# A change to a kernel

A Trainium2 kernel in Tile for eight cores. Each change is traced through the code before it is run; then its result is given, and at the end why.

## The inputs

From the reference program:

~~~python
kernel_name = 'mk_adaln_d1_jaxref_r8_fa9763'
~~~

The reference program's inputs, by name, type and shape, before any split over the cores:

~~~text
L0_attn_x: bfloat16 [1, 2048, 128]
L0_attn_w_qkv: bfloat16 [128, 16, 192]
L0_attn_b_qkv: bfloat16 [16, 192]
L0_attn_w_out: bfloat16 [16, 64, 128]
L0_attn_b_out: bfloat16 [128]
L0_ffn_Wg: bfloat16 [128, 8]
L0_ffn_bg: bfloat16 [8]
L0_ffn_W1: bfloat16 [8, 128, 512]
L0_ffn_b1: bfloat16 [8, 512]
L0_ffn_W2: bfloat16 [8, 512, 128]
L0_ffn_b2: bfloat16 [8, 128]
L0_c: bfloat16 [1, 128]
L0_wmod: bfloat16 [128, 768]
~~~

## The kernel

This version passes the check below. Parts that the changes do not touch are left out, as marked.

~~~python
import contextlib
import math
import ml_dtypes
import numpy as np
import concourse.bass as bass
import concourse.tile as tile
from concourse import mybir
F32 = mybir.dt.float32
BF16 = mybir.dt.bfloat16
ALU = mybir.AluOpType
ACTF = mybir.ActivationFunctionType
AX = mybir.AxisListType
PSUM = bass.MemoryType.PSUM
S, D, H, DH = 2048, 128, 16, 64
E, HF = 8, 512
NCH = 4
SCALE = 1.0 / math.sqrt(192.0)
RC_MIN, RC_MAX = 1e-25, 1e10
GRAM_MAX = 7.0 ** 4
BIAS_MAX = 9.0
GROUP = [list(range(8))]
def input_shard_spec():
    return {}
def _bf(a):
    return np.asarray(a, dtype=np.float32).astype(ml_dtypes.bfloat16)
def _rope_tables():
    inv = 1.0 / 10000.0 ** (np.arange(0, DH, 2, dtype=np.float32) / DH)
    fr = np.arange(S, dtype=np.float32)[:, None] * inv[None, :]
    cos, sin = np.cos(fr).T, np.sin(fr).T
    c = np.concatenate([cos] * 4, 0)
    s = np.concatenate([-sin, sin] * 2, 0)
    return np.stack([c, s], 0)
def _slope8(h):
    return 8.0 * 2.0 ** (-0.5 * (h + 1))
def _split3(a):
    a = np.asarray(a, dtype=np.float64)
    out = []
    for _ in range(3):
        t = a.astype(np.float32).astype(ml_dtypes.bfloat16)
        out.append(t.astype(np.float64))
        a = a - out[-1]
    return out
def _pos_table():
    pos = np.arange(S, dtype=np.float64)
    out = np.ones((8, 2, 6, 2, S))
    for r in range(8):
        for a in range(2):
            for i, t in enumerate(_split3(pos * _slope8(r + 8 * a) / SCALE)):
                out[r, a, i, 0] = t
                out[r, a, 3 + i, 1] = -t
    return out
def _mask_table():
    i = np.arange(128)
    q = i.reshape(16, 8).T.reshape(-1)
    keep = i[:, None] <= q[None, :]
    return np.stack([np.where(keep, 0.0, -60000.0), keep], 1)
LAT = {
    ("PE", "ACT"): 230, ("PE", "DVE"): 230, ("PE", "PE"): 0, ("ACT", "ACT"): 143, ("DVE", "DVE"): 127,
}
PRIORITY = [
    -12.89, -146.52, 4.89, -11.64, -8.05, -17.27, -7.47, -73.43, 32.17, 4.34, 213.41, 10.81, -31.9, 19.42,
    39.75, 53.52, 204.54, 36.48, 15.39, -76.71, 29.07, -15.46, -23.33, 216.47, -49.02, -24.47, 0.43, -28.97,
    -41.98, -10.82, -43.66, -37.92, -12.12, -36.67, -7.03, 79.63, -33.33, -35.63, -168.37, 30.96, -62.71,
    16.1, 4.77, -33.04, -59.03, 80.87, -27.17, -28.32, 207.3, -67.62, -45.64, 9.91, -41.03, -71.67, 34.32,
    21.84, -29, -24.13, -26.91, 31.13, 67.76, -21.23, 16.21, 15.39, 205.66, 38.14, 0.44, 19.17, 38.38, 29.73,
    36.01, 209.5, 50.74, 217.02, 195.66, -26.07, 212.86, 60.26, -6.52, 217.22, 48.53, 16.23, -26.1, -6.72,
    -28.6, -43.18, -64.19, 68.59, 65.65, -13.1, 218.65, 227.25, 33.69, 33.63, -41.74, -17.18, -1.27, 9.29,
    -6.8, 217.22, 90.15, 61.81, 22.53, -56.02, 21.94, -6.44, 12.13, -16.96, 33.85, 40.26, 14.35, -10.79, 2.44,
    -21.49, -19.75, 211.47, 194.41, -33.83, 15.95, -7.69, -26.02, 24.12, -27.28, 212.87, 19.86, -11.48, 14.44,
    -16.19, -7.13, 224.51, -8.16, -146.71, 0.12, -23.38, -168.29, -36.29, -15.24, 33.24, 49.72, -146.61, 2.4,
    52.21, 4.57, -13.57, 14.76, 28.54, 3.7, 29.7, 14.85, 8.8, 15.92, 33.6, 19.14, 39.43, -21.39, 14.51,
    209.63, 220.21, 4.78, 31.58, 209.01, 74.15, 86.24, 4.9, -8.5, 246.22, 15.49, -1.79, -38.67, -65.91, 15.8,
    60.78, 22.53, -15.05, -35.76, 1.23, 6.57, -31.98, -22.42, 51.63, 72.9, 14.67, -8.78, -10.4, -31.05, 10.79,
    222.03, -56.8, -31.6, -1.94, -25.96, 70.73, 197.36, -42.05, -28.72, 15.12, 34.34, -65.98, 11.51, 8.28,
    -6.61, 0.97, -5.92, -11.57, 70.32, 216.49, 30.55, 9.19, -23.23, 9.19, -41.39, 4.01, 33.75, 38.24, 33.51,
    -21.72, 11.36, -140.1, -51.06, 195.64, 18.12, 29.04, 30.93, -16.53, -43.75, 222.29, -10.81, 30.71,
    -142.81, 232.23, 29.45, -77.21, -23.23, 38.1, 249.73, 15.41, 197.46, -77.16, 5.69, 19.93, 213.92, 213.8,
    220.27, 7.47, -16.89, -2.93, 12.98, 20.63, -27.26, -9.23, -50.41, -39.28, 1.13, -1.55, -46.98, -27.92,
    -17.12, 15.27, 39.54, 7.63, 31.16, -36.38, -46.61, 42.85, -2.65, 31.42, -49.71, -18.25, -15.06, 234.16,
    30.15, -12, -57.01, 51.12, 34.74, -5.93, -42.1, -15.3, -38.48, 225.24, 1.74, 48.23, 77.43, -29.96, 31.61,
    -1.42, -4.53, -162.34, 9.75, -4.32, 31.57, 32.38, -44.66, 42.31, -61.95, -146.52, 223.98, 216.95, -21.52,
    -56.92, -29.58, -11.01, 49.99, 243.07, 216.51, 217.52, 22.95, -29.55, -36.2, 198.16, -7.17, -20.39, 30.24,
    38.8, 76.23, 46.67, 7.24, 38.14, 207.44, 22.76, -19.09, -37.74, 31.53, -12.44, -20.9, 29.47, -19.17,
    -0.29, 4.03, 31.49, 79.27, -19.3, 39.37, 222.45, -33.31, 221.94, 58.81, -21.49, -78.42, 9.73, 43.52, -7.7,
    33.99, 228.47, 1000, 1000, 1000, 1000, 1000, 1000, 1000, 1000, 1000, 1000, 1000, 1000, 1000, 1000, 1000,
    1000, 1000, 1000, 1000, 1000, 1000, 1000, 1000, 1000, 1000, 1000, 1000, 1000, 1000, 1000, 1000, 1000,
    1000, 1000, 1000, 1000, 1000, 1000, 1000, 1000, 1000, 1000, 1000, 1000, 1000, 1000, 1000, 1000, 1000,
    1000, 1000, 1000, 1000, 1000, 1000, 1000, 1000, 1000, 1000, 1000, 1000, 1000, 1000, 1000, 1000, 1000,
    222.96, 217.63, -65.9,
]
WAYS = (
    "000000000000000100000000001000002000010120202000011000020110000000010000000110000000020000"
    "000000000000000000000000000000000000000000010000000000000000000000000000000000000000000020"
    "000200000000000000000000000000000000000000000000000202002220000000000000000000000000001000"
    "000020002000200020000000200000000000000000010000000000020002000200000002000000000000000000"
    "00000000000000000000000000000000000000000000000000000"
)
class Op:
    def __init__(self, eng, cost, fn, deps, key, uses):
        self.eng, self.cost, self.fn, self.key = eng, cost, fn, key
        self.deps = [d for d in deps if d is not None]
        self.uses = list(uses)
        self.fin = None
        self.alt = None
        self.late_cost = None
        self.real = None
        self.absent = False
        self.chain = None
class Slot:
    def __init__(self, ring, make):
        self.ring, self.make, self.idx, self.users, self.tile = ring, make, None, [], None
    def get(self):
        if self.tile is None:
            self.tile = self.make()
        return self.tile
class Ring:
    def __init__(self, bufs):
        self.bufs, self.order = bufs, []
    def new(self, make):
        return Slot(self, make)
class Plan:
    def __init__(self):
        self.ops = []
        self.free = {}
    def op(self, eng, cost, fn, deps=(), key=0.0, uses=()):
        o = Op(eng, cost, fn, deps, key, uses)
        for u in o.uses:
            u.users.append(o)
        self.ops.append(o)
        return o
    def rank(self, keys, ways):
        for o, k, w in zip(self.ops, keys, ways, strict=True):
            o.key = k
            if o.alt and w != "0":
                eng = list(o.alt)[int(w) - 1]
                o.alt = {eng: o.alt[eng]}
    def _after(self, d, eng):
        return d.fin + LAT.get((d.eng, eng), 150 if d.eng != eng else 60)
    def _start(self, o):
# ... lines 140 to 155 left out
    def issue(self, slack=120, slow=0.4):
        left = list(self.ops)
        while any(o.key < 1000 for o in left):
            best = {}
            for o in left:
                if o.alt:
                    ways = []
                    for eng, cost in o.alt.items():
                        o.eng = eng
                        t = self._start(o)
                        if t is not None:
                            ways.append((t + cost, t, eng, cost))
                    if not ways:
                        continue
                    _, t, o.eng, o.cost = min(ways)
                    if o.real:
                        o.cost = o.real[o.eng]
                else:
                    t = self._start(o)
                    if o.late_cost is not None and t is not None:
                        cost = o.late_cost()
                        if cost is None:
                            o.fin = max(d.fin for d in o.deps) - 1000
                            o.absent = True
                            break
                        o.cost = cost
                if t is not None:
                    best.setdefault(o.eng, []).append((t, o))
            if o.absent:
                left.remove(o)
                continue
            pick = None
            for eng, cand in best.items():
                t0 = min(t for t, _ in cand)
                wait = max(slack, min(slow * min(o.cost for t, o in cand if t == t0), 300))
                t, o = min(((t, o) for t, o in cand if t <= t0 + wait), key=lambda a: (a[1].key, a[0]))
                if pick is None or t < pick[0]:
                    pick = (t, o)
            t, o = pick
            for u in o.uses:
                if u.idx is None:
                    u.idx = len(u.ring.order)
                    u.ring.order.append(u)
            o.fin = t + o.cost
            self.free[o.eng] = o.fin
            if o.chain is not None:
                o.chain.append(o)
            left.remove(o)
            o.fn()
        self.ops = []
def _act(n):
    return 52 + 0.832 * n
def _dvp(n):
    return 130 + 1.04 * n
def kernel(tc, ins, outs):
# ... lines 211 to 223 left out
    ET = mybir.EngineType
# ... lines 225 to 230 left out
    ):
        ps_s = scores_stack.enter_context(tc.psum_pool(name="ps_s", bufs=2))
        hidden = []
        def hidden_pool():
            if not hidden:
                scores_stack.close()
                hidden.append(hidden_stack.enter_context(tc.psum_pool(name="ps_h", bufs=3)))
            return hidden[0]
        cT = cst.tile([128, 1], BF16, name="cT")
        wm = cst.tile([128, 768], BF16, name="wm")
        ident = cst.tile([128, 128], BF16, name="ident")
        x0 = cst.tile([128, 4, 128], BF16, name="x0")
        xl = cst.tile([128, 2, 128], BF16, name="xl")
        xo = cst.tile([128, 2, 128], BF16, name="xo")
        wq = cst.tile([128, 2, 192], BF16, name="wq")
        brow = cst.tile([1, 2, 192], BF16, name="brow")
        rope = [cst.tile([128, 2, 512], BF16, name=f"rope{c}") for c in range(NCH)]
        cm = cst.tile([128, 2, 128], BF16, name="cm")
        sel = cst.tile([128, 8, 128], BF16, name="sel")
        wo = cst.tile([128, 8, 128], BF16, name="wo")
        bo_bc = cst.tile([128, 128], BF16, name="bo_bc")
        b1c = cst.tile([128, E, 4], BF16, name="b1c")
        b2t = cst.tile([8, 128], BF16, name="b2t")
        wg = cst.tile([128, 8], BF16, name="wg")
        bgr = cst.tile([128, 8], BF16, name="bgr")
        w1 = [cst.tile([128, 4, HF], BF16, name=f"w1_{i}") for i in range(2)]
        w2 = [cst.tile([128, 4, 4, 128], BF16, name=f"w2_{i}") for i in range(2)]
        kq = [cst.tile([128, 2, S], BF16, name=f"kq{h}") for h in range(2)]
        pad = [slice(64, 128), slice(0, 64)]
        own = [slice(0, 64), slice(64, 128)]
        va = [cst.tile([128, 4, 2, 65], BF16, name=f"va{c}") for c in range(NCH)]
        b2g = cst.tile([128, 128], BF16, name="b2g")
        cr = cst.tile([128, 128], BF16, name="cr")
        half = cst.tile([128, 2], BF16, name="half")
        eps = cst.tile([128, 1], F32, name="eps")
        ones = cst.tile([128, 128], BF16, name="ones")
        def load_rope(c):
            return nc.sync.dma_start(
                out=rope[c][:], in_=rope_d[:, :, 512 * c : 512 * (c + 1)].rearrange("s p t -> p s t")
            )
# ... lines 271 to 303 left out
        def late_loads(after):
            tc.add_manual_dep(
# ... lines 306 to 323 left out
        a2a_in = [cst.tile([128, 8, 128], BF16, name=f"a2a_in{i}") for i in range(2)]
        a2a_out = [cst.tile([128, 8, 128], BF16, name=f"a2a_out{i}") for i in range(2)]
        fin_in = [cst.tile([128, 130 - 2 * i], BF16, name=f"fin_in{i}") for i in range(2)]
        fin_out = [cst.tile([128, 8, 130 - 2 * i], BF16, name=f"fin_out{i}") for i in range(2)]
        h_in = cst.tile([128, 2, 128], BF16, name="h_in")
        hT0 = cst.tile([128, 512], BF16, name="hT0")
        hT = cst.tile([128, 2, 8, 128], BF16, name="hT")
        def spread(dst, src, pattern):
            with tc.collective(replica_groups=GROUP, shared_outs=[dst[:]], sems=1) as cc:
                (recv,) = cc.sems
                inc = cc.remote_dma_broadcast_einops(dst[:], src[:], remote_sem=recv, **pattern)
                cc.wait_inc(recv, inc, acquire=[dst[:]])
        GATHER = dict(repeat="R p f -> S p R f")
        SWAP = dict(rearrange="R p S f -> S p R f")
        with tc.manual_schedule(engines={ET.PE, ET.Activation, ET.DVE, ET.SP, ET.Pool}):
# ... lines 339 to 352 left out
            sc = cst.tile([128, 1], F32, name="sc")
            sil = cst.tile([128, 1], BF16, name="sil")
            st = cst.tile([128, 6, 6], F32, name="st")
            mv = cst.tile([128, 6, 2], F32, name="mv")
            rs = cst.tile([128, 6], F32, name="rs")
            nm = cst.tile([128, 6], F32, name="nm")
            xh = cst.tile([128, 6, 128], BF16, name="xh")
            modc = cst.tile([128, 4], F32, name="modc")
# ... lines 361 to 369 left out
            wide = ps_s.tile([128, 8, 128], F32, name="wide", tag="sp")
            def warm(n):
                for _ in range(n):
                    nc.tensor.matmul(wide[:, 0, :], ident[:], ident[:], start=True, stop=True)
            warm(14)
            pm = ps_w.tile([128, 8], F32, name="pm", tag="w")
# ... lines 376 to 390 left out
            wrot = cst.tile([128, 2, 2, 64], BF16, name="wrot")
            wq4 = wq[:].rearrange("d h (s f) -> d s h f", s=3)
            wpk = cst.tile([128, 3, 2, 64], BF16, name="wpk")
            nc.gpsimd.tensor_copy(wpk[:], wq4)
            bpk = cst.tile([1, 5, 2, 64], BF16, name="bpk")
# ... lines 396 to 417 left out
            pt4 = ps_s.tile([128, 512], BF16, name="pt4", tag="sp")
            ptl = ps_av.tile([128, 2, 128], BF16, name="ptl", tag="av0")
            pbc = ps_w.tile([128, 8], F32, name="pbc", tag="w")
# ... lines 421 to 438 left out
            bcol = cst.tile([128, 5], F32, name="bcol")
# ... lines 440 to 447 left out
            gate = cst.tile([128, 2, 128], F32, name="gate")
            def new_w(shape, dt, name):
                return rs_w.new(lambda: ps_w.tile(shape, dt, name=name, tag="w"))
            def new_s(name):
                return rs_s.new(lambda: ps_s.tile([128, 8, 128], F32, name=name, tag="sp"))
            loaded = {}
            def prep(c, key, by_act, on_pool):
                h = (
                    hT0[:] if c == 0 else
                    hT[:, c // 2, 4 * (c % 2) : 4 * (c % 2) + 4, :].rearrange("p a b -> p (a b)")
                )
                src = [] if c == 0 else [got_h]
                done, evs = {}, {}
                for s in (1, 0):
                    halves = []
                    for i in range(2):
                        w = (wpk, wrot)[i][:, s, :, :].rearrange("d h f -> d (h f)")
                        p = new_w([128, 512], F32, "p")
                        def project(p=p, w=w, s=s, i=i):
                            inst = nc.tensor.matmul(p.get()[:], w, h, start=True, stop=True)
                            if (c, s, i) == (1, 1, 0):
                                late_loads(inst)
                        mm = plan.op("PE", 264, project, src, key, [p])
                        if (c, s, i) == (1, 1, 0):
                            t = mm
                            for name, wait in (
                                ("rope", 3300), ("small", 2600), ("w1_0", 1500), ("w2_0", 1600),
                                ("w1_1", 1600), ("w2_1", 1500),
                            ):
                                t = loaded[name] = plan.op("X", wait, lambda: None, [t], key)
                        t = cst.tile([128, 512], BF16, name=f"t{c}_{s}_{i}")
                        bias = bcol[:, 3 * i + s : 3 * i + s + 1]
                        tab = rope[c][:, i, :]
                        def evac(t=t, p=p, b=bias, tab=tab, me=(s, i)):
                            if evs[me].eng == "ACT":
                                nc.scalar.activation(t[:], p.get()[:], ACTF.Identity, bias=b)
                            else:
                                nc.vector.scalar_tensor_tensor(
                                    t[:], p.get()[:], b, tab, op0=ALU.add, op1=ALU.mult
                                )
                        def turn(t=t, tab=tab, me=(s, i)):
                            if evs[me].eng == "ACT":
                                nc.vector.tensor_tensor(t[:], t[:], tab, op=ALU.mult)
                        ev = evs[(s, i)] = plan.op(
                            "DVE", 663, evac, [mm, loaded["rope"] if c == 3 else None], key, [p])
                        ev.alt = {"ACT": 571} if by_act == 1 else {"ACT": 571, "DVE": 663} if by_act else {"DVE": 663}
                        ev = plan.op("DVE", 335, turn, [ev], key)
                        ev.late_cost = lambda me=(s, i): 335 if evs[me].eng == "ACT" else 0
                        halves.append((t, ev))
                    (t0, e0), (t1, e1) = halves
                    for a in range(2):
                        def add(a=a, s=s, t0=t0, t1=t1):
                            (nc.gpsimd if done[(s, a)].eng == "Pool" else nc.vector).tensor_tensor(
                                kq[a][own[a], 1 - s, 512 * c : 512 * c + 512],
                                t0[own[a], :], t1[own[a], :], op=ALU.add,
                            )
# ... lines 504 to 509 left out
                def vproj():
                    for t in range(4):
                        nc.tensor.matmul(
                            pv.get()[:, t, :, :].rearrange("p h f -> p (h f)"),
                            h[:, 128 * t : 128 * t + 128],
                            wpk[:, 2, :, :].rearrange("d h f -> d (h f)"), start=True, stop=True,
                        )
                mm = plan.op("PE", 270, vproj, src, key + 0.5, [pv])
                def vout():
                    if done["v"].eng == "ACT":
                        nc.scalar.copy(va[c][:, :, :, 0:64], pv.get()[:])
                    else:
                        nc.vector.tensor_copy(va[c][:, :, :, 0:64], pv.get()[:])
                done["v"] = plan.op("ACT", 478, vout, [mm], key + 0.5, [pv])
                done["v"].alt = {"ACT": 478, "DVE": 598} if by_act else {"DVE": 598}
                return done
            def runs(group):
                res, i = [], 0
                while i < len(group):
                    h, kt, qt = group[i]
                    n = 1
                    while (
                        i + n < len(group)
                        and group[i + n] == (h, kt, qt + n)
                        and (i + n) % 4 != 0
                    ):
                        n += 1
                    res.append((i, h, kt, qt, n))
                    i += n
                return res
# ... lines 540 to 558 left out
            rcs = cst.tile([128, 8, 4], F32, name="rcs")
            safe = cst.tile([128, 34], F32, name="safe")
            nc.gpsimd.memset(safe[:], 1.0)
            sane = []
            def bounds():
                kb = 16
                wn = cst.tile([128, 2, 64], BF16, name="wn")
                sab = cst.tile([128, 1], BF16, name="sab")
                gm = cst.tile([128, 128], BF16, name="gm")
                nc.gpsimd.memset(gm[:], 0.0)
                g2 = cst.tile([128, 128], F32, name="g2")
                part = cst.tile([128, 2], F32, name="part")
                partb = cst.tile([128, 2], BF16, name="partb")
                up_ = cst.tile([128, 1], F32, name="up_")
                op = plan.op
                a = op("Pool", 580, lambda: nc.gpsimd.tensor_scalar(
                    wn[:], wpk[:, 0:2, 0, :], modc[:, 1:2], None, op0=ALU.mult), [], kb)
                wu = cst.tile([128, 2, 64], BF16, name="wu")
                bu = cst.tile([1, 2, 64], BF16, name="bu")
                def pack():
                    nc.gpsimd.tensor_copy(wu[:], wpk[:, 0:2, 0, :])
                    nc.gpsimd.tensor_copy(bu[:], bpk[:, 0:2, 0, :])
                    nc.gpsimd.tensor_copy(sab[:], modc[:, 0:1])
                b = op("Pool", 600, pack, [], kb)
                pw_ = new_w([128, 132], F32, "pw_")
                def gram():
                    w = wn[:].rearrange("d s f -> d (s f)")
                    nc.tensor.matmul(pw_.get()[:, 0:128], w, w, start=True, stop=True)
                    nc.tensor.matmul(
                        pw_.get()[:, 128:129], wu[:].rearrange("d s f -> d (s f)"), sab[:], start=True, stop=False)
                    nc.tensor.matmul(
                        pw_.get()[:, 128:129], bu[:].rearrange("d s f -> d (s f)"), ones[0:1, 0:1], start=False, stop=True)
                a = op("PE", 150, gram, [a, b], kb, [pw_])
                def diag():
                    for i in range(2):
                        nc.vector.tensor_copy(gm[own[i], own[i]], pw_.get()[own[i], own[i]])
                    nc.vector.tensor_copy(up_[:], pw_.get()[:, 128:129])
                a = op("DVE", 400, diag, [a], kb, [pw_])
                px_ = new_w([128, 128], F32, "px_")
                b = op("PE", 70, lambda: nc.tensor.matmul(
                    px_.get()[:], gm[:], gm[:], start=True, stop=True), [a], kb, [px_])
                def squares():
                    nc.scalar.activation(g2[:], px_.get()[:], ACTF.Square, accum_out=part[:, 0:1])
                b = op("ACT", 158, squares, [b], kb, [px_])
                def scaled():
                    nc.vector.tensor_scalar(partb[:, 0:1], part[:, 0:1], 1.0 / GRAM_MAX, None, op0=ALU.mult)
                    nc.vector.scalar_tensor_tensor(
                        partb[:, 1:2], up_[:], 1.0 / BIAS_MAX, up_[:], op0=ALU.mult, op1=ALU.mult)
                b = op("DVE", 150, scaled, [b], kb)
                py_ = new_w([2, 2], F32, "py_")
                b = op("PE", 70, lambda: nc.tensor.matmul(
                    py_.get()[:], partb[:], half[:], start=True, stop=True), [b], kb, [py_])
                return op("DVE", 75, lambda: nc.vector.tensor_scalar(
                    safe[0:2, 32:34], py_.get()[:], 1.0, None, op0=ALU.is_le), [b], kb, [py_])
            def attend(c):
                av = [
                    rs_av[hh].new(lambda hh=hh: ps_av.tile(
# ... lines 616 to 623 left out
                for gi, group in enumerate(groups[c]):
                    g = gstart[c] + gi
                    sp = new_s("sp")
                    n = len(group)
                    P = rs_p.new(lambda: cst.tile([128, 8, 128], BF16, name="P", tag="P", bufs=10))
                    deps = []
                    for a, kt, qt in group:
                        deps += [made[c][(0, a)], made[kt // 4][(1, a)]]
                    def score(group=group, sp=sp):
                        opened = set()
                        near = [o for o, u in enumerate(group) if u[0] == 0 and u[1] == u[2]]
                        if near:
                            assert near[0] // 4 == near[-1] // 4
                            opened.add(near[0] // 4)
                            nc.tensor.matmul(
                                sp.get()[:, near[0] : near[-1] + 1, :], ident[:],
                                cm[:, 0:1, :].broadcast_to([128, len(near), 128]),
                                start=True, stop=False, skip_group_check=True,
                            )
                        for o, a, kt, qt, n in runs(group):
                            nc.tensor.matmul(
                                sp.get()[:, o : o + n, :].rearrange("k t (s p) -> k t s p", s=8),
                                kq[a][:, 0, 128 * kt : 128 * kt + 128],
                                kq[a][:, 1, 128 * qt : 128 * (qt + n)].rearrange(
                                    "d (t p s) -> d t s p", p=16, s=8),
                                start=o // 4 not in opened, stop=True, skip_group_check=True,
                            )
                    nd = sum(1 for u in group if u[0] == 0 and u[1] == u[2])
                    so = plan.op("PE", 66 * (n + nd), score, deps, g, [sp])
                    ex = plan.op(
                        "ACT", _act(128 * n),
                        lambda sp=sp, P=P, n=n: nc.scalar.activation(
                            P.get()[:, 0:n, :], sp.get()[:, 0:n, :], ACTF.Exp, scale=SCALE
                        ), [so], g, [sp, P],
                    )
                    ready = [ex]
                    exps.append(ex)
                    far = [o for o, u in enumerate(group) if u[0] == 1 and u[1] == u[2]]
                    if far:
                        def mask(P=P, far=far, g=g):
                            t = P.get()[:, far[0] : far[-1] + 1, :]
                            (nc.gpsimd if masks[g].eng == "Pool" else nc.vector).tensor_tensor(
                                t, t, cm[:, 1:2, :].broadcast_to([128, len(far), 128]), op=ALU.mult
                            )
                        masks[g] = plan.op("DVE", 335, mask, [ex], g, [P])
                        masks[g].alt = {"DVE": 75 + 65 * len(far), "Pool": 1110}
                        ready.append(masks[g])
                    for hh in range(2):
                        part = [
                            (o, u) for o, u in enumerate(group) if (u[2] - 4 * c) // 2 == hh
                        ]
                        if not part:
                            continue
                        deps = list(ready) + last[hh][-1:]
                        deps += [made[u[1] // 4]["v"] for _, u in part]
                        def value(part=part, hh=hh, P=P, c=c):
                            for o, (a, kt, qt) in part:
                                total[(a, qt)] -= 1
                                nc.tensor.matmul(
                                    av[hh].get()[:, qt % 2, a, :],
                                    P.get()[:, o, :], va[kt // 4][:, kt % 4, a, :],
                                    start=first[hh], stop=total[(a, qt)] == 0, skip_group_check=True,
                                )
                                first[hh] = False
# ... lines 688 to 692 left out
                for hh in range(2):
                    rc = rcs[:, 2 * c + hh, :].rearrange("p (a b) -> p a b", a=2)
                    on = cst.tile([128, 2, 2, 64], BF16, name=f"on{c}_{hh}")
# ... lines 696 to 708 left out
                    def trans(hh=hh, on=on):
                        v = pt2.get()[:].rearrange("d (t q) -> d t q", t=4)
                        for j in range(2):
                            t = 2 * hh + j
                            nc.tensor.transpose(
                                v[:, t, :],
                                on[:, j, :, :].rearrange("p h f -> p (h f)"), ident[:],
                            )
# ... lines 717 to 719 left out
                    t0 = 0 if c < 3 else 2 * hh
                    def leave(t0=t0, t1=2 * hh + 2):
                        nc.vector.tensor_scalar(
                            a2a_in[c // 2][:, :, 64 * (c % 2) + 16 * t0 : 64 * (c % 2) + 16 * t1]
                            .rearrange("d s (t p) -> d t s p", p=16),
                            pt2.get()[:].rearrange("d (t s p) -> d t s p", t=4, s=8)[:, t0:t1, :, :],
                            bcol[:, 2:3], None, op0=ALU.add,
                        )
# ... lines 728 to 739 left out
            a = plan.op("DVE", 90, lambda: nc.vector.tensor_scalar(
                s32, rcs[:], RC_MIN, None, op0=ALU.is_ge), recips, 99)
            a = plan.op("DVE", 90, lambda: nc.vector.scalar_tensor_tensor(
                s32, rcs[:], RC_MAX, s32, op0=ALU.is_le, op1=ALU.mult), [a], 99)
            flagged = plan.op("DVE", 90, lambda: nc.vector.tensor_reduce(
                fin_in[0][:, 128:129], safe[:], op=ALU.min, axis=AX.X), [a, *sane], 99)
# ... lines 746 to 748 left out
            sil_bc = cst.tile([128, 128], BF16, name="sil_bc")
            o1 = plan.op("DVE", 75, lambda: nc.vector.tensor_copy(sil_bc[:], sil[:].broadcast_to([128, 128])), [], k0)
            pg = new_w([128, 2, 128], F32, "pg")
            def gate_mm():
                nc.tensor.matmul(pg.get()[:, 0, :], sil_bc[:], wm[:, 256:384], start=True, stop=True)
                nc.tensor.matmul(pg.get()[:, 1, :], sil_bc[:], wm[:, 640:768], start=True, stop=True)
            o2 = plan.op("PE", 150, gate_mm, [o1], k0, [pg])
            gsg = cst.tile([128, 2, 128], F32, name="gsg")
            graw = cst.tile([128, 2, 128], F32, name="graw")
# ... lines 758 to 768 left out
            wos = cst.tile([128, 8, 128], BF16, name="wos")
            xb = cst.tile([128, 2, 128], F32, name="xb")
            gb0 = cst.tile([128, 128], F32, name="gb0")
            nb1 = cst.tile([128, E, 4], F32, name="nb1")
            pb1 = cst.tile([128, E, 4], F32, name="pb1")
            w2s = [cst.tile([128, 4, 128], BF16, name=f"w2s{e}") for e in range(E)]
            bulk = loaded["small"]
            o5 = [
                plan.op("Pool", 630, lambda i=i: nc.gpsimd.tensor_tensor(
                    wos[:, 2 * i : 2 * i + 2, :], wo[:, 2 * i : 2 * i + 2, :],
                    gate[:, 0:1, :].broadcast_to([128, 2, 128]), op=ALU.mult), [o4, bulk], kl)
                for i in range(4)
            ]
            o = plan.op("Pool", 383, lambda: nc.gpsimd.tensor_tensor(
                gb0[:], bo_bc[:], gate[:, 0, :], op=ALU.mult), [o4, bulk], kl)
            o5.append(plan.op("Pool", 623, lambda: nc.gpsimd.tensor_tensor(
                xb[:], xo[:], gb0[:].unsqueeze(1).broadcast_to([128, 2, 128]), op=ALU.add), [o], kl))
            o5.append(plan.op("Pool", 250, lambda: nc.gpsimd.tensor_scalar(
                nb1[:], b1c[:], -1.0, None, op0=ALU.mult), [bulk], kl))
            o5.append(plan.op("Pool", 250, lambda: nc.gpsimd.tensor_copy(pb1[:], b1c[:]), [bulk], kl))
            scaled = []
            for e in range(E):
                def scale(e=e):
                    (nc.gpsimd if scaled[e].eng == "Pool" else nc.vector).tensor_tensor(
                        w2s[e][:], w2[e // 4][:, e % 4, :, :],
                        gate[:, 1:2, :].broadcast_to([128, 4, 128]), op=ALU.mult,
                    )
# ... lines 796 to 798 left out
            o6 = plan.op("Pool", 250, lambda: nc.gpsimd.tensor_tensor(
                b2g[0:8, :], b2t[:], gate[0:8, 1, :], op=ALU.mult), [o4, bulk], kl)
            pc_ = new_w([128, 8], F32, "pc_")
            crc = cst.tile([128, 8], BF16, name="crc")
            def const_mm(e):
                for k in range(4):
                    nc.tensor.matmul(
                        pc_.get()[:, e : e + 1], w2s[e][:, k, :], b1c[:, e, k : k + 1],
                        start=k == 0, stop=k == 3,
                    )
# ... lines 809 to 811 left out
            o = plan.op("DVE", 75, lambda: nc.vector.tensor_copy(crc[:], pc_.get()[:]), [o], 14, [pc_])
            pr_ = new_w([8, 128], BF16, "pr_")
            o = plan.op("PE", 66, lambda: nc.tensor.transpose(pr_.get()[:], crc[:], ident[:]), [o], 14, [pr_])
            consts = plan.op("DVE", 200, lambda: nc.vector.tensor_tensor(
                cr[0:8, :], pr_.get()[:], b2g[0:8, :], op=ALU.add), [o, o6], 14, [pr_])
            kept = {}
            def ffn(pc, begin, key, akey, ekey, early=0):
                wide_ = early == 0
                def sb(shape, dt, name):
                    if (name, pc) not in kept:
                        kept[(name, pc)] = cst.tile(shape, dt, name=f"{name}{pc}")
                    return kept[(name, pc)]
                op = plan.op
                po = new_w([128, 128], F32, "po")
                def proj():
                    for r in range(8):
                        nc.tensor.matmul(
                            po.get()[:], a2a_out[pc][:, r, :], wos[:, r, :], start=r == 0, stop=r == 7
                        )
                a = op("PE", 535, proj, [begin, *o5], key, [po])
                x1 = sb([128, 128], F32, "x1")
                a = op("DVE", 263, lambda: nc.vector.tensor_tensor(
                    x1[:], po.get()[:], xb[:, pc, :], op=ALU.add), [a], key, [po])
# ... lines 835 to 843 left out
                a = op("DVE", 256, lambda: nc.vector.tensor_scalar(
                    xh2[:], x1[:], mv2[:, 0:1], rs2[:, 0:1], op0=ALU.subtract, op1=ALU.mult), [a], key)
                pt = new_w([128, 128], BF16, "pt3")
                a = op("PE", 80, lambda: nc.tensor.transpose(pt.get()[:], xh2[:], ident[:]), [a], key, [pt])
                h2 = sb([128, 128], BF16, "h2")
                hn = op("DVE", 252, lambda: nc.vector.tensor_scalar(
                    h2[:], pt.get()[:], modc[:, 3:4], modc[:, 2:3], op0=ALU.mult, op1=ALU.add),
                    [a], key, [pt])
                pgt = new_w([128, 8], F32, "pgt")
                def gate_in():
                    nc.tensor.matmul(pgt.get()[:], ones[:], bgr[:], start=True, stop=False)
                    nc.tensor.matmul(pgt.get()[:], h2[:], wg[:], start=False, stop=True)
# ... lines 856 to 859 left out
                a = op("DVE", 75, lambda: nc.vector.tensor_scalar(
                    gt[:], gt[:], 1.0, None, op0=ALU.add), [a], key + .2)
                a = op("DVE", 119, lambda: nc.vector.reciprocal(gt[:], gt[:]), [a], key + .2)
                gwo = op("DVE", 75, lambda: nc.vector.scalar_tensor_tensor(
                    gw[:], gt[:], 0.5, gt[:], op0=ALU.is_gt, op1=ALU.mult), [a], key + .2)
# ... lines 865 to 867 left out
                for e in range(E):
# ... lines 869 to 871 left out
                    def bank(name, shape, b):
                        return rs_av[b].new(lambda: ps_av.tile(shape, F32, name=name, tag=f"av{b}"))
# ... lines 874 to 878 left out
                    else:
                        ph = rs_h.new(lambda: hidden_pool().tile([128, 4, 128], F32, name="ph", tag="ph"))
# ... lines 881 to 887 left out
                    def up(e=e, view=view):
                        for k in range(4):
                            nc.tensor.matmul(
                                view()[:, k, :],
                                w1[e // 4][:, e % 4, :].rearrange("d (p c) -> d c p", c=4)[:, k, :],
                                h2[:], start=True, stop=True,
                            )
# ... lines 895 to 898 left out
                    hd = sb([128, 4, 128], BF16, f"hd{e}")
                    def evac(e=e, view=view, hd=hd, i=i):
                        if evs[i].eng == "ACT":
                            for k in range(4):
                                nc.scalar.activation(
                                    hd[:, k, :], view()[:, k, :], ACTF.Relu, bias=pb1[:, e, k : k + 1])
                        else:
                            nc.vector.tensor_tensor(
                                hd[:], view(), nb1[:, e, :].unsqueeze(2).broadcast_to([128, 4, 128]),
                                op=ALU.max,
                            )
# ... lines 910 to 912 left out
                    def down(e=e, hd=hd, pe_=pe_):
                        row = b2g if evs[e].eng == "ACT" else cr
                        nc.tensor.matmul(pe_.get()[:], sel[:, e, :], row[:], start=True, stop=False)
                        for k in range(4):
                            nc.tensor.matmul(
                                pe_.get()[:], hd[:, k, :], w2s[e][:, k, :], start=False, stop=k == 3,
                            )
                    d = op("PE", 335, down, [ev, consts, scaled[e]], kk, [pe_])
                    def mix(e=e, pe_=pe_):
                        n = len(mixed)
                        mixed.append(e)
                        nc.vector.scalar_tensor_tensor(
                            fin_in[pc][:, 0:128] if n == 7 else acc[:], pe_.get()[:], gw[:, e : e + 1],
                            x1[:] if n == 0 else acc[:], op0=ALU.mult, op1=ALU.add,
                        )
# ... lines 928 to 931 left out
            def deliver(pc):
                spread(fin_out[pc], fin_in[pc], GATHER)
                nc.sync.dma_start(
                    out=out[0, 1024 * pc : 1024 * (pc + 1), :].rearrange("(p r) d -> p r d", r=8),
                    in_=fin_out[pc][:, :, 0:128],
                )
# ... lines 938 to 940 left out
            def spins(slot, first, n):
                def spin():
                    for _ in range(2):
                        nc.tensor.matmul(slot.get(), ident[:], ident[:], start=True, stop=True)
                o = first
                for _ in range(n):
                    o = plan.op("PE", 130, spin, [o], 1000, [slot])
            spins(Ring(1).new(lambda: hidden_pool().tile([128, 512], F32, name="hot", tag="hot", bufs=1)[:, 0:128]), exps[-1], 50)
            spins(rs_av[0].new(lambda: ps_av.tile([128, 128], F32, name="hot0", tag="av0")[:]), None, 16)
            low = cst.tile([128, 1], BF16, name="low")
            a = plan.op("DVE", 90, lambda: nc.vector.tensor_reduce(
                low[:], fin_out[0][:, :, 128], op=ALU.min, axis=AX.X), [d0], 150)
            pu = new_w([1, 1], F32, "pu")
            a = plan.op("PE", 60, lambda: nc.tensor.matmul(
                pu.get()[:], low[:], ones[:, 0:1], start=True, stop=True), [a], 150, [pu])
            unsafe = cst.tile([1, 1], mybir.dt.int32, name="unsafe")
            plan.op("DVE", 75, lambda: nc.vector.tensor_scalar(
                unsafe[:], pu.get()[:], 127.5, None, op0=ALU.is_lt), [a], 150, [pu])
            loaded.clear()
            plan.rank(PRIORITY, WAYS)
            plan.issue()
            redo = nc.values_load(unsafe[0:1, 0:1], min_val=0, max_val=1)
            deliver(1)
        def exact(fb, fa):
            gone = fb.tile([128, 31, 128], BF16, name="gone", bufs=1)
# ... lines 966 to 970 left out
            with tc.For_i(0, 16) as i:
                qt = 15 - i
                on = fb.tile([128, 2, 64], BF16, name="on")
                for a in range(2):
                    fs = fb.tile([128, S], F32, name="fs")
                    qs = fb.tile([128, 128], BF16, name="qs")
                    nc.vector.tensor_copy(qs[:], kq[a][:, 1, bass.ds(qt * 128, 128)])
                    for j in range(0, S, 512):
                        ps = hidden_pool().tile([128, 512], F32, name="ps", tag="ph")
# ... lines 980 to 984 left out
                    top = fb.tile([128, 1], F32, name="top")
                    nc.vector.tensor_reduce(top[:], fs[:], op=ALU.max, axis=AX.X)
                    nc.vector.tensor_scalar(top[:], top[:], -SCALE, None, op0=ALU.mult)
                    P = fb.tile([128, S], BF16, name="Px")
                    nc.scalar.activation(P[:], fs[:], ACTF.Exp, scale=SCALE, bias=top[:, 0:1])
                    pa = ps_av.tile([128, 65], F32, name="pa", tag=f"av{a}")
                    for j in range(NCH):
                        px = ps_w.tile([128, 4, 128], BF16, name="px", tag="w")
# ... lines 993 to 996 left out
                        PT = fb.tile([128, 4, 128], BF16, name="PT")
# ... lines 998 to 1005 left out
                po = ps_w.tile([128, 128], BF16, name="pot", tag="w")
# ... lines 1007 to 1011 left out
        with tc.If(redo > 0), tc.sbuf_pool(name="fb", bufs=2) as fb:
            fa = fb.tile([128, 16, 8, 16], BF16, name="fa", bufs=1)
# ... lines 1014 to 1023 left out
~~~

## The check

Each version is built for the chip and then run in the instruction-level simulator with its race detector on. The run must end, and the outputs must be finite and agree with the reference within bounds. A version can fail by a data race, a semaphore race, a deadlock, NaN or inf, wrong values, a read of memory that it has not written, or a refusal by the build. The simulator fills memory that was never written with NaN and refuses most reads of bytes that still belong to an earlier tile. Tile gives a tile its slot at its first write; tiles of one tag take their slots in the order in which the code first writes them, while other ready work may be reordered; a deadlock over slots is found when the kernel is built. The race detector takes semaphore waits and drains, with what follows from them, as order. Queue order serves between TensorE's matmuls and transposes, except in the row-tile case below; on another engine it does not order a compute instruction's write after an earlier compute instruction's read, whatever the distance. It also counts as data races, when nothing orders them, two engines on one PSUM bank and 32-partition quadrant, reads included; two matmuls from different row tiles of one tiling mode into one bank and quadrant; and two Pool instructions in which different Q7 cores both read or both write the same 16 partitions, the cores being counted from each operand's start partition. A wait on an engine's compute instruction covers its earlier compute instructions. Most reads of SBUF or PSUM bytes last written under another tensor's name are refused, padding included.

## Change 1, to the kernel above

~~~diff
--- before.py
+++ after.py
@@ -14,6 +14,7 @@
 S, D, H, DH = 2048, 128, 16, 64
 E, HF = 8, 512
 NCH = 4
+TURN = (3,)
 SCALE = 1.0 / math.sqrt(192.0)
 RC_MIN, RC_MAX = 1e-25, 1e10
 GRAM_MAX = 7.0 ** 4
@@ -53,48 +54,10 @@
     i = np.arange(128)
     q = i.reshape(16, 8).T.reshape(-1)
     keep = i[:, None] <= q[None, :]
-    return np.stack([np.where(keep, 0.0, -60000.0), keep], 1)
+    return np.stack([np.where(keep, 3e38, 0.0), keep], 1)
 LAT = {
     ("PE", "ACT"): 230, ("PE", "DVE"): 230, ("PE", "PE"): 0, ("ACT", "ACT"): 143, ("DVE", "DVE"): 127,
 }
-PRIORITY = [
-    -12.89, -146.52, 4.89, -11.64, -8.05, -17.27, -7.47, -73.43, 32.17, 4.34, 213.41, 10.81, -31.9, 19.42,
-    39.75, 53.52, 204.54, 36.48, 15.39, -76.71, 29.07, -15.46, -23.33, 216.47, -49.02, -24.47, 0.43, -28.97,
-    -41.98, -10.82, -43.66, -37.92, -12.12, -36.67, -7.03, 79.63, -33.33, -35.63, -168.37, 30.96, -62.71,
-    16.1, 4.77, -33.04, -59.03, 80.87, -27.17, -28.32, 207.3, -67.62, -45.64, 9.91, -41.03, -71.67, 34.32,
-    21.84, -29, -24.13, -26.91, 31.13, 67.76, -21.23, 16.21, 15.39, 205.66, 38.14, 0.44, 19.17, 38.38, 29.73,
-    36.01, 209.5, 50.74, 217.02, 195.66, -26.07, 212.86, 60.26, -6.52, 217.22, 48.53, 16.23, -26.1, -6.72,
-    -28.6, -43.18, -64.19, 68.59, 65.65, -13.1, 218.65, 227.25, 33.69, 33.63, -41.74, -17.18, -1.27, 9.29,
-    -6.8, 217.22, 90.15, 61.81, 22.53, -56.02, 21.94, -6.44, 12.13, -16.96, 33.85, 40.26, 14.35, -10.79, 2.44,
-    -21.49, -19.75, 211.47, 194.41, -33.83, 15.95, -7.69, -26.02, 24.12, -27.28, 212.87, 19.86, -11.48, 14.44,
-    -16.19, -7.13, 224.51, -8.16, -146.71, 0.12, -23.38, -168.29, -36.29, -15.24, 33.24, 49.72, -146.61, 2.4,
-    52.21, 4.57, -13.57, 14.76, 28.54, 3.7, 29.7, 14.85, 8.8, 15.92, 33.6, 19.14, 39.43, -21.39, 14.51,
-    209.63, 220.21, 4.78, 31.58, 209.01, 74.15, 86.24, 4.9, -8.5, 246.22, 15.49, -1.79, -38.67, -65.91, 15.8,
-    60.78, 22.53, -15.05, -35.76, 1.23, 6.57, -31.98, -22.42, 51.63, 72.9, 14.67, -8.78, -10.4, -31.05, 10.79,
-    222.03, -56.8, -31.6, -1.94, -25.96, 70.73, 197.36, -42.05, -28.72, 15.12, 34.34, -65.98, 11.51, 8.28,
-    -6.61, 0.97, -5.92, -11.57, 70.32, 216.49, 30.55, 9.19, -23.23, 9.19, -41.39, 4.01, 33.75, 38.24, 33.51,
-    -21.72, 11.36, -140.1, -51.06, 195.64, 18.12, 29.04, 30.93, -16.53, -43.75, 222.29, -10.81, 30.71,
-    -142.81, 232.23, 29.45, -77.21, -23.23, 38.1, 249.73, 15.41, 197.46, -77.16, 5.69, 19.93, 213.92, 213.8,
-    220.27, 7.47, -16.89, -2.93, 12.98, 20.63, -27.26, -9.23, -50.41, -39.28, 1.13, -1.55, -46.98, -27.92,
-    -17.12, 15.27, 39.54, 7.63, 31.16, -36.38, -46.61, 42.85, -2.65, 31.42, -49.71, -18.25, -15.06, 234.16,
-    30.15, -12, -57.01, 51.12, 34.74, -5.93, -42.1, -15.3, -38.48, 225.24, 1.74, 48.23, 77.43, -29.96, 31.61,
-    -1.42, -4.53, -162.34, 9.75, -4.32, 31.57, 32.38, -44.66, 42.31, -61.95, -146.52, 223.98, 216.95, -21.52,
-    -56.92, -29.58, -11.01, 49.99, 243.07, 216.51, 217.52, 22.95, -29.55, -36.2, 198.16, -7.17, -20.39, 30.24,
-    38.8, 76.23, 46.67, 7.24, 38.14, 207.44, 22.76, -19.09, -37.74, 31.53, -12.44, -20.9, 29.47, -19.17,
-    -0.29, 4.03, 31.49, 79.27, -19.3, 39.37, 222.45, -33.31, 221.94, 58.81, -21.49, -78.42, 9.73, 43.52, -7.7,
-    33.99, 228.47, 1000, 1000, 1000, 1000, 1000, 1000, 1000, 1000, 1000, 1000, 1000, 1000, 1000, 1000, 1000,
-    1000, 1000, 1000, 1000, 1000, 1000, 1000, 1000, 1000, 1000, 1000, 1000, 1000, 1000, 1000, 1000, 1000,
-    1000, 1000, 1000, 1000, 1000, 1000, 1000, 1000, 1000, 1000, 1000, 1000, 1000, 1000, 1000, 1000, 1000,
-    1000, 1000, 1000, 1000, 1000, 1000, 1000, 1000, 1000, 1000, 1000, 1000, 1000, 1000, 1000, 1000, 1000,
-    222.96, 217.63, -65.9,
-]
-WAYS = (
-    "000000000000000100000000001000002000010120202000011000020110000000010000000110000000020000"
-    "000000000000000000000000000000000000000000010000000000000000000000000000000000000000000020"
-    "000200000000000000000000000000000000000000000000000202002220000000000000000000000000001000"
-    "000020002000200020000000200000000000000000010000000000020002000200000002000000000000000000"
-    "00000000000000000000000000000000000000000000000000000"
-)
 class Op:
     def __init__(self, eng, cost, fn, deps, key, uses):
         self.eng, self.cost, self.fn, self.key = eng, cost, fn, key
@@ -458,9 +421,41 @@
                 )
                 src = [] if c == 0 else [got_h]
                 done, evs = {}, {}
+                def turned(s):
+                    p = new_w([128, 512], F32, "p")
+                    w = wpk[:, s, :, :].rearrange("d h f -> d (h f)")
+                    mm = plan.op(
+                        "PE", 264, lambda: nc.tensor.matmul(p.get()[:], w, h, start=True, stop=True),
+                        src, key, [p])
+                    plain, t0, t1 = (
+                        cst.tile([128, 512], BF16, name=f"{n}{c}_{s}") for n in ("plain", "ta", "tb"))
+                    bias = bcol[:, s : s + 1]
+                    def evac():
+                        if ev.eng == "ACT":
+                            nc.scalar.activation(plain[:], p.get()[:], ACTF.Identity, bias=bias)
+                        else:
+                            nc.vector.tensor_scalar(plain[:], p.get()[:], bias, None, op0=ALU.add)
+                    def move():
+                        for b in range(4):
+                            nc.sync.dma_start(
+                                out=t1[32 * b : 32 * b + 32, :], in_=plain[32 * (b ^ 1) : 32 * (b ^ 1) + 32, :])
+                    ev = plan.op("DVE", 600, evac, [mm], key, [p])
+                    ev.alt = {"ACT": 571, "DVE": 600}
+                    m = plan.op("SP", 1520, move, [ev, loaded["w2_1"]], key)
+                    m = plan.op("W", 1400, lambda: None, [m], key)
+                    res = []
+                    for i, to, of, dep in ((0, t0, plain, ev), (1, t1, t1, m)):
+                        def f(i=i, to=to, of=of):
+                            (nc.gpsimd if made_by[i].eng == "Pool" else nc.vector).tensor_tensor(
+                                to[:], of[:], rope[c][:, i, :], op=ALU.mult)
+                        o = plan.op("DVE", 335, f, [dep, loaded["rope"]], key)
+                        o.alt = {"DVE": 335, "Pool": 1110}
+                        res.append((to, o))
+                    made_by = [o for _, o in res]
+                    return res
                 for s in (1, 0):
-                    halves = []
-                    for i in range(2):
+                    halves = turned(s) if c in TURN else []
+                    for i in range(0 if halves else 2):
                         w = (wpk, wrot)[i][:, s, :, :].rearrange("d h f -> d (h f)")
                         p = new_w([128, 512], F32, "p")
                         def project(p=p, w=w, s=s, i=i):
@@ -490,7 +485,7 @@
                                 nc.vector.tensor_tensor(t[:], t[:], tab, op=ALU.mult)
                         ev = evs[(s, i)] = plan.op(
                             "DVE", 663, evac, [mm, loaded["rope"] if c == 3 else None], key, [p])
-                        ev.alt = {"ACT": 571} if by_act == 1 else {"ACT": 571, "DVE": 663} if by_act else {"DVE": 663}
+                        ev.alt = {"DVE": 663, "ACT": 571}
                         ev = plan.op("DVE", 335, turn, [ev], key)
                         ev.late_cost = lambda me=(s, i): 335 if evs[me].eng == "ACT" else 0
                         halves.append((t, ev))
@@ -521,7 +516,7 @@
                     else:
                         nc.vector.tensor_copy(va[c][:, :, :, 0:64], pv.get()[:])
                 done["v"] = plan.op("ACT", 478, vout, [mm], key + 0.5, [pv])
-                done["v"].alt = {"ACT": 478, "DVE": 598} if by_act else {"DVE": 598}
+                done["v"].alt = {"ACT": 478, "DVE": 598}
                 return done
             def runs(group):
                 res, i = [], 0
@@ -630,26 +625,15 @@
                     for a, kt, qt in group:
                         deps += [made[c][(0, a)], made[kt // 4][(1, a)]]
                     def score(group=group, sp=sp):
-                        opened = set()
-                        near = [o for o, u in enumerate(group) if u[0] == 0 and u[1] == u[2]]
-                        if near:
-                            assert near[0] // 4 == near[-1] // 4
-                            opened.add(near[0] // 4)
-                            nc.tensor.matmul(
-                                sp.get()[:, near[0] : near[-1] + 1, :], ident[:],
-                                cm[:, 0:1, :].broadcast_to([128, len(near), 128]),
-                                start=True, stop=False, skip_group_check=True,
-                            )
                         for o, a, kt, qt, n in runs(group):
                             nc.tensor.matmul(
                                 sp.get()[:, o : o + n, :].rearrange("k t (s p) -> k t s p", s=8),
                                 kq[a][:, 0, 128 * kt : 128 * kt + 128],
                                 kq[a][:, 1, 128 * qt : 128 * (qt + n)].rearrange(
                                     "d (t p s) -> d t s p", p=16, s=8),
-                                start=o // 4 not in opened, stop=True, skip_group_check=True,
+                                start=True, stop=True, skip_group_check=True,
                             )
-                    nd = sum(1 for u in group if u[0] == 0 and u[1] == u[2])
-                    so = plan.op("PE", 66 * (n + nd), score, deps, g, [sp])
+                    so = plan.op("PE", 66 * n, score, deps, g, [sp])
                     ex = plan.op(
                         "ACT", _act(128 * n),
                         lambda sp=sp, P=P, n=n: nc.scalar.activation(
@@ -658,16 +642,21 @@
                     )
                     ready = [ex]
                     exps.append(ex)
-                    far = [o for o, u in enumerate(group) if u[0] == 1 and u[1] == u[2]]
-                    if far:
-                        def mask(P=P, far=far, g=g):
-                            t = P.get()[:, far[0] : far[-1] + 1, :]
-                            (nc.gpsimd if masks[g].eng == "Pool" else nc.vector).tensor_tensor(
-                                t, t, cm[:, 1:2, :].broadcast_to([128, len(far), 128]), op=ALU.mult
+                    for head in range(2):
+                        diag = [o for o, u in enumerate(group) if u[0] == head and u[1] == u[2]]
+                        if not diag:
+                            continue
+                        def mask(P=P, diag=diag, at=(g, head)):
+                            t = P.get()[:, diag[0] : diag[-1] + 1, :]
+                            (nc.gpsimd if masks[at].eng == "Pool" else nc.vector).tensor_tensor(
+                                t, t, cm[:, at[1] : at[1] + 1, :].broadcast_to([128, len(diag), 128]),
+                                op=ALU.mult if at[1] else ALU.min,
                             )
-                        masks[g] = plan.op("DVE", 335, mask, [ex], g, [P])
-                        masks[g].alt = {"DVE": 75 + 65 * len(far), "Pool": 1110}
-                        ready.append(masks[g])
+                        o = masks[(g, head)] = plan.op("DVE", 335, mask, [ex], g, [P])
+                        o.alt = {"DVE": 75 + 65 * len(diag), "Pool": 100 + 250 * len(diag)}
+                        if head == 0:
+                            del o.alt["Pool"]
+                        ready.append(o)
                     for hh in range(2):
                         part = [
                             (o, u) for o, u in enumerate(group) if (u[2] - 4 * c) // 2 == hh
@@ -957,7 +946,6 @@
             plan.op("DVE", 75, lambda: nc.vector.tensor_scalar(
                 unsafe[:], pu.get()[:], 127.5, None, op0=ALU.is_lt), [a], 150, [pu])
             loaded.clear()
-            plan.rank(PRIORITY, WAYS)
             plan.issue()
             redo = nc.values_load(unsafe[0:1, 0:1], min_val=0, max_val=1)
             deliver(1)
~~~

### Trace

1. The hunks in order.
   - `TURN = (3,)` is a new constant, used in `prep`.
   - `_mask_table` plane 0 goes from 0/-60000 to 3e38/0. It feeds `cm[:, 0, :]`; plane 1 stays 1/0.
   - `PRIORITY` and `WAYS` are dropped, as is `plan.rank(...)` at the end.
   - `turned(s)` is new: one "w" PSUM tile, SBUF tiles `plain`, `ta`, `tb` of [128, 512] BF16, four SP DMAs, and two multiplies by `rope[c]`.
   - `ev.alt` and `done["v"].alt` now always allow both ACT and DVE.
   - `score` loses the identity matmul that added the mask; each run now uses `start=True`.
   - `mask` runs for both heads: `ALU.min` with plane 0 for head 0, `ALU.mult` with plane 1 for head 1.

2. Mask values. The table goes to `cm` in BF16. Is 3e38 representable there? The BF16 maximum is about 3.39e38, so it stays finite. For head 0, `min(P, 3e38)` keeps a kept entry and `min(P, 0.0)` gives 0 for a dropped one, since exp is never negative. The result equals a causal mask.

3. Magnitude before the mask. The -60000 used to arrive before the exp. Now a dropped entry of head 0 goes through `ACTF.Exp` with a positional term of slope·(k−q). `_slope8(0)` is 8·2^-0.5 = 5.66, and k−q reaches 127, so the exponent is near 718. The fp32 exp overflows past about 88.7, so `P` briefly holds +inf on core 0. Core 5 (slope 1) still gives 127, and core 7 (slope 0.5) gives 63.5, which is finite.
   Does that inf reach a sum? `ready` contains `ex` and the mask op, and `value` depends on `list(ready)`, so the PE reads `P` only after `ALU.min` has replaced inf by 0. With `mult` it would have been inf·0 = NaN; head 0 does not use `mult`.
   Head 1 uses `mult`: its largest slope is `_slope8(8)` = 8·2^-4.5 = 0.354, and 127·0.354 = 45 stays finite. What remains is whether an inf in an intermediate tile is itself refused. Nothing printed asserts finiteness on `P`, but the overflow is real.

4. Mask operands. `t = P.get()[:, diag[0] : diag[-1] + 1, :]` must have the size of `broadcast_to([128, len(diag), 128])`. For head 0 the removed matmul used the same `near` slice and length, so contiguity already held there; for head 1 `far` did the same. In-place DVE `tensor_tensor` on SBUF BF16 with identical input and output patterns is elementwise. `del o.alt["Pool"]` leaves head 0 on DVE, and `masks[at].eng` is read at issue time, after assignment. `at=(g, head)` and `diag` are bound as defaults, so the loop variable does not leak. A group holding both heads has two masks on disjoint column slices of `P`, perhaps on different engines; SBUF has no bank conflict and the bytes differ.

5. PSUM accumulation in `score`. Several runs can sit in one bank, each with `start=True, stop=True`. Does a later start damage an earlier run? The Trainium skill's PSUM page says `first_mm` clears the bits over the bank, not the data. Every run is a single matmul that overwrites, and none accumulates later, so bits cleared by a neighbour have no effect. `runs` breaks where `(i + n) % 4 == 0`, so each output is at most 512 fp32, one bank. All are TensorE at the same row position, K = 128, so queue order serves.

6. `turned` arithmetic, c = 3. `p = w.T h` for s = 1, then `plain = p + bcol[:, s]`. `move` for b = 0 copies `plain[32:64]` to `t1[0:32]`; b = 1 copies `plain[0:32]` to `t1[32:64]`; b = 2 copies `plain[96:128]` to `t1[64:96]`; b = 3 copies `plain[64:96]` to `t1[96:128]`. All 128 rows of `t1` are written. The table is [-sin, sin]·2 per 32 rows, so row 0 becomes x0·cos − x32·sin: the rotate-half of each 64-wide head. Bias travels with `plain`, matching the separately biased `wrot` path. Each DMA slice walks partitions through dim 0 only.

7. Binding in `turned`. `evac` reads `ev`, and `f` reads `made_by`; both are locals of one call, assigned before `plan.issue` runs any `fn`. `f` binds `i`, `to`, `of`. `res` is a list of two `(tile, op)` pairs, fitting `(t0, e0), (t1, e1) = halves`. `range(0 if halves else 2)` skips the old loop. The `(c, s, i) == (1, 1, 0)` branch, which fills `loaded` and calls `late_loads`, is at c = 1 and still runs. At c = 3 the passing code already read `loaded["rope"]`, and that same loop fills `loaded["w2_1"]`. `clear()` comes later.

8. Order around the DMAs. `plain` is written by ACT or DVE and read by SP DMAs; `t1` is written by four DMAs and read and rewritten by DVE or Pool. All are tracked tiles, and Tile puts semaphores on such cross-processor dependencies. The op "W" of 1400 only models time. SP is in the `manual_schedule` engines, and `move` follows the modelled loads, so SP does not hold back a load its own wait needs. These are plain copies, so the transpose hazards of the DMA page do not arise.

9. Pool cores. If `f` runs on Pool, core k serves partitions 16k on. A Pool add for a = 1 starts at partition 64, where core 0 would read bytes of `t1` that core 4 read and wrote in `f`. Is it ordered? The add consumes `f`'s output, a true dependency needing a wait; the Trainium skill's GPSIMD page says that queue order alone does not hold between cores, and Tile tracks this dependency. Closed by the RAW on `t1[own[a], :]`.

10. Engine alternatives. `evac` already branches on ACT or DVE, and `turn` multiplies only after ACT. `vout` has both branches. ACT and DVE may both read PSUM; Pool never gets a PSUM operand here.

11. Schedule without `rank`. Keys now come from the calls: `key`, `g`, 14, 16, 99, 150; spins stay at 1000, so the loop ends. Could `hidden_pool()` close `ps_s` while a score is still to come? The `spins` on `hidden_pool()` hang on `exps[-1]`, the last group by rising `g`, and each score's key rises with the group. `_start` and parts of `attend` and `ffn` are left out, so slot readiness cannot be followed completely; nothing printed shows a cycle. A slot is indexed in issue order, which is also its first-write order.

12. Space. For c = 3 four 1 KiB `t` tiles go and six come: 2 KiB more per partition, which is small.

13. Weighing. The mask and rotation arithmetic are exact, the dependencies are carried by tracked tiles, and no operand is illegal. The riskiest new access is the overflowed `P` of head 0, closed by `op=ALU.mult if at[1] else ALU.min` ahead of `value`; next is the changed issue order. The forecast is a pass, with some doubt over inf on the way.

Verdict before the run: it passes the check (chance of passing: 69 in 100).

### Result

The version produced NaN or inf.

~~~text
concourse.bass_interp.WorkerFailure: Worker process crashed during simulation: 1 (exit code 1), 2 (exit code 1), 3 (exit code 1), 4 (exit code 1), 5 (exit code 1), 6 (exit code 1), 7 (exit code 1)
Worker 1 raised bass_rust.NonfiniteError: dt.float32@sp_470_set:[[1024, 128], [1, 1024]]_acted has 25312 nonfinite elements, 19.3115234375%
(The other workers' errors are in this exception's `raised`, and on stderr.)
~~~

## Trying a fix

Step 3 found this overflow. The refused `[128, 1024]` output of `ACTF.Exp` has 25312 nonfinite elements: 4 x 6328, four diagonal blocks with k-q >= 16, as slope 5.66 gives. Masking `P` comes too late. The repair caps head 0's scores in PSUM with DVE `min` before the exp.

~~~diff
--- before.py
+++ after.py
@@ -55,5 +55,5 @@
     q = i.reshape(16, 8).T.reshape(-1)
     keep = i[:, None] <= q[None, :]
-    return np.stack([np.where(keep, 3e38, 0.0), keep], 1)
+    return np.stack([np.where(keep, 3e38, -60000.0), keep], 1)
 LAT = {
     ("PE", "ACT"): 230, ("PE", "DVE"): 230, ("PE", "PE"): 0, ("ACT", "ACT"): 143, ("DVE", "DVE"): 127,
@@ -635,26 +635,30 @@
                             )
                     so = plan.op("PE", 66 * n, score, deps, g, [sp])
+                    scored = [so]
+                    near = [o for o, u in enumerate(group) if u[0] == 0 and u[1] == u[2]]
+                    if near:
+                        def cap(sp=sp, near=near):
+                            t = sp.get()[:, near[0] : near[-1] + 1, :]
+                            nc.vector.tensor_tensor(
+                                t, t, cm[:, 0:1, :].broadcast_to([128, len(near), 128]), op=ALU.min
+                            )
+                        scored.append(plan.op("DVE", _dvp(128 * len(near)), cap, [so], g, [sp]))
                     ex = plan.op(
                         "ACT", _act(128 * n),
                         lambda sp=sp, P=P, n=n: nc.scalar.activation(
                             P.get()[:, 0:n, :], sp.get()[:, 0:n, :], ACTF.Exp, scale=SCALE
-                        ), [so], g, [sp, P],
+                        ), scored, g, [sp, P],
                     )
                     ready = [ex]
                     exps.append(ex)
-                    for head in range(2):
-                        diag = [o for o, u in enumerate(group) if u[0] == head and u[1] == u[2]]
-                        if not diag:
-                            continue
-                        def mask(P=P, diag=diag, at=(g, head)):
+                    diag = [o for o, u in enumerate(group) if u[0] == 1 and u[1] == u[2]]
+                    if diag:
+                        def mask(P=P, diag=diag, g=g):
                             t = P.get()[:, diag[0] : diag[-1] + 1, :]
-                            (nc.gpsimd if masks[at].eng == "Pool" else nc.vector).tensor_tensor(
-                                t, t, cm[:, at[1] : at[1] + 1, :].broadcast_to([128, len(diag), 128]),
-                                op=ALU.mult if at[1] else ALU.min,
+                            (nc.gpsimd if masks[g].eng == "Pool" else nc.vector).tensor_tensor(
+                                t, t, cm[:, 1:2, :].broadcast_to([128, len(diag), 128]), op=ALU.mult
                             )
-                        o = masks[(g, head)] = plan.op("DVE", 335, mask, [ex], g, [P])
+                        o = masks[g] = plan.op("DVE", 335, mask, [ex], g, [P])
                         o.alt = {"DVE": 75 + 65 * len(diag), "Pool": 100 + 250 * len(diag)}
-                        if head == 0:
-                            del o.alt["Pool"]
                         ready.append(o)
                     for hh in range(2):
~~~

Dropped scores become at most -60000 before `ACTF.Exp`, so `P` gets 0 there; kept scores pass `min` with 3e38 unchanged. The new DVE write is fp32, has one PSUM input, and is ordered by Tile between the matmuls and the exp. It takes no new space. The remaining risk is a second fault that the early stop hid, in the `turned` path, the Pool choices or the unranked issue order. Chance of passing: 72 in 100.

The patched version passed the check.

The patched version passed, so capping head 0's scores before `ACTF.Exp` cures the overflow, and the `turned` path, the Pool choices and the unranked order raised nothing in this run. It was not run on a chip. It gives up head 0's mask on `P`: in groups with a head 0 diagonal block, the exp now also waits for the DVE `min`. The `cap` and table hunks were not tested apart.

## Why change 1 failed

By the printed check a version fails by NaN or inf, and the run shows that this covers an activation's own result, whatever overwrites it later. Before the change, the `ident` matmul put -60000 on head 0's dropped scores ahead of the exp, leaving an exponent of about -4330 plus a positional term of at most about 718.

On a chip only the checker objects, by the printed code (not run): `value` depends on the mask through `ready`, and min with 0.0 turns an overflowed entry into 0.

The trace in hindsight. Step 3 found the fault and let it go. It closed with "Nothing printed asserts finiteness on `P`", but the printed check lists "NaN or inf" as a failure and does not limit it to the outputs. The step left open whether an inf in an intermediate tile is refused, and the forecast went as if only what reaches `value` counts.

Comparing 127·`_slope8(r)` with 88.7 for each core would have shown that the positional term passes the limit on cores 0 to 6, whatever the schedule. The overflow that step 3 computed for cores 0 and 5 was already enough to fail the version. The message fits: 25312 elements need slope 5.66, which is core 0, while slope 4, which is core 1, would give about 4 x 5565 = 22260. So the workers are probably counted from 1, and the seven that failed would be cores 0 to 6.

Step 13 then called the overflow closed by `ALU.min`. That op runs after the activation and protects the sum, not the activation's result. The patched version keeps `min` but applies it to the scores before the exp. It keeps `ALU.mult` after the exp for head 1, where the positional term stays at 127·0.354 = 45.

To carry over. When a causal mask moves from before an exp to after it, compute the largest exponent of the entries to be masked on every core against the fp32 limit near 88.7. This simulator rejects an inf in the activation's own result, even if the next op would remove it.
